# A change to a kernel

A Trainium2 kernel in raw Bass. Each change is traced through the code before it is run; then its result is given, and at the end why.

## The inputs

From the reference program:

~~~python
kernel_name = 'mk_gnn_ffn_d1_gnn_r8_0b0455'
~~~

The reference program's inputs, by name, type and shape:

~~~text
x: float32 [1250, 768]
src: int32 [20000]
dst: int32 [20000]
L0_gnn_W_fc: float32 [64, 64]
L0_gnn_attn_l: float32 [12, 64]
L0_gnn_attn_r: float32 [12, 64]
L0_gnn_W_res: float32 [64, 64]
L0_ffn_gate_w: float32 [32, 768]
L0_ffn_W1: float32 [32, 768, 256]
L0_ffn_b1: float32 [32, 256]
L0_ffn_W2: float32 [32, 256, 256]
L0_ffn_b2: float32 [32, 256]
L0_ffn_W3: float32 [32, 256, 256]
L0_ffn_b3: float32 [32, 256]
L0_ffn_Wl: float32 [32, 256, 768]
L0_ffn_bl: float32 [32, 768]
~~~

## The kernel

This version passes the check below. Parts that the changes do not touch are left out, as marked.

~~~python
from contextlib import ExitStack
import concourse.bass as bass
from concourse import mybir
ALU = mybir.AluOpType
ACT = mybir.ActivationFunctionType
AX = mybir.AxisListType
F32 = mybir.dt.float32
BF16 = mybir.dt.bfloat16
F16 = mybir.dt.float16
I32 = mybir.dt.int32
U32 = mybir.dt.uint32
RMAX = bass.bass_isa.ReduceOp.max
P = 128
SLOPE = 0.2
LN_EPS = 1e-5
WSLOTS = 4
BIAS1 = 4
BT = 4
SLOTS = 16
APB = 10
MAX_RANGE = 60.0
FAR = 8192.0
GROUPS = (0, 43, 60, 74, 86, 96, 105, 113, 121, 129, 136, 142, 149, 155, 157)
class Chain:
    def __init__(self, eng, sem):
        self.eng, self.sem, self.n = eng, sem, 0
    def link(self, ins):
        ins.then_inc(self.sem, 1)
        self.n = self.n + 1
        self.eng.wait_ge(self.sem, self.n)
def at_col(a, i):
    return a[:, i:i + 1] if isinstance(i, int) else a[:, bass.ds(i, 1)]
def at_mid(a, i):
    return a[:, i] if isinstance(i, int) else a[:, bass.ds(i, 1)].squeeze(1)
def run(eng, n, body, chain=None, links=0, first=False):
    n0 = chain.n if chain else 0
    if first:
        body(0, False)
    with eng.Fori(int(first), n - 1) as q:
        if chain:
            chain.n = n0 + q * links
        body(q, False)
    if chain:
        chain.n = n0 + (n - 1) * links
    body(n - 1, True)
def gnn_moe_kernel(nc, x, src, dst, W_fc, attn_l, attn_r, W_res, gate_w,
                   W1, b1, W2, b2, W3, b3, Wl, bl, out, h2_dram, y_dram, res_dram):
    N, F = x.shape
    H, D = attn_l.shape
    E = src.shape[0]
    NX, _, HID = W1.shape
    NT = -(-N // P)
    NP = NT * P
    LAST = N - (NT - 1) * P
    C6 = F // P
    HC = HID // P
    ET = E // P
    EREM = E - ET * P
    NE = ET + 1
    ETP = 160
    ET1 = ETP - P
    D1 = D + 1
    DX = D + 2
    FX = H * DX
    HH = H // 2
    OT = 2 * N // P
    NG = len(GROUPS) - 1
    NB = -(-NE // BT)
    RB = SLOTS // BT
    assert NT == 10 and F == 768 and H == 12 and D == 64 and NX == 32 and HID == 256
    assert GROUPS[-1] == NE and EREM == 32 and NP - N <= P
    h_dram = nc.dram_tensor("edge_rows", (NP, FX), F32, kind="Internal").ap()
    dm_dram = nc.dram_tensor("dst_cols", (NE * P,), BF16, kind="Internal").ap()
    with ExitStack() as ctx:
        def sb(name, shape, dt=F32):
            return ctx.enter_context(nc.sbuf_tensor(name, shape, dt))
        def sem(name):
            return ctx.enter_context(nc.semaphore(name))
        banks = [ctx.enter_context(nc.psum_tensor(f"bank{i}", [P, 512], F32)) for i in range(6)]
        duo = ctx.enter_context(nc.psum_tensor("duo", [P, 2, 512], F32))
# ... lines 81 to 100 left out
        base = xs[:, :].rearrange("p (t f) -> p t f", t=NT)
        hT = hres[:, :].rearrange("p (t c n) -> p t c n", t=NT, c=C6)
        G = ring[:, :].rearrange("p (s h e) -> p s h e", s=SLOTS, h=H)
# ... lines 104 to 112 left out
        gate_n = carve(ring, o, [F], parts=NX)
        bn = carve(ring, o + F, [3, HID], parts=NX)
        o += 2 * F
        bdn = carve(ring, o, [2, P])
        at = carve(ring, o + 2 * P, [C6, 2, 2])
# ... lines 118 to 131 left out
        def bias_bank(t, i):
            return banks[(1 + 2 * (t % 3) + i) % 6][:, 0:F // 2]
# ... lines 134 to 144 left out
        YR = 4
# ... lines 146 to 171 left out
        ident = sb("ident", [P, P])
        ones_f = sb("ones_f", [P, P])
        ones_b = sb("ones_b", [P, P], BF16)
        before = sb("before", [P, P], BF16)
        zeros = sb("zeros", [P, 1])
        iota_p = sb("iota_p", [P, P], F16)
        iota_c = sb("iota_c", [P, 1])
# ... lines 179 to 184 left out
        sd_t = sb("sd_t", [P, 2, ETP])
# ... lines 186 to 189 left out
        fd = sb("fd", [P, ETP])
        dd = sb("dd", [P, ETP])
        first = sb("first", [P, NG])
# ... lines 193 to 205 left out
        red = sb("red", [P, 4])
# ... lines 207 to 241 left out
        (const_ready, const2_ready, pool_chain, dve_chain, edges_zeroed, edges_in, gnnw_zeroed, gnnw_in,
# ... lines 243 to 250 left out
         slots_done, slots_ready, bias_done, base_ready, xg_zeroed, xg_turned, xgT_a, xgT_d,
         l1_done, g1_ready, l2_done, g2_ready, l3_done, z_ready, l4a_done, l4_done, ya_ready,
         yd_ready, gathers_begun, scatters_begun, rank_max_ready, rank_all_ready, flag3_ready,
         extra_step, ex_in_w, ex_in_x, ex_out, sum_ready, out_done) = [sem(n) for n in (
             "const_ready const2_ready pool_chain dve_chain edges_zeroed edges_in gnnw_zeroed gnnw_in "
             "small_in edges_float dmr_ready dm_out edges_turned first_spread first_taken si_ready ndm_ready "
             "bd_turned bd_ready bda_done bda_ready var1_ready sd1_ready h_ready h_turned hT_ready "
             "ft_done ft_ready h_out oht_ready red_ready red_turned top_ready top_spread flag2_ready "
# ... lines 259 to 263 left out
             "slots_done slots_ready bias_done base_ready xg_zeroed xg_turned xgT_a xgT_d "
             "l1_done g1_ready l2_done g2_ready l3_done z_ready l4a_done l4_done ya_ready "
             "yd_ready gathers_begun scatters_begun rank_max_ready rank_all_ready flag3_ready "
             "extra_step ex_in_w ex_in_x ex_out sum_ready out_done").split()]
        x_in = [sem(f"x_in{i}") for i in range(NT)]
        oht_in = [sem(f"oht_in{i}") for i in range(4)]
        g_in = [sem(f"g_in{i}") for i in range(RB)]
        h2_out = [sem(f"h2_out{i}") for i in range(2)]
        w_in = [sem(f"w_in{i}") for i in range(WSLOTS)]
# ... lines 273 to 276 left out
        WE = 3 * NE
        WT = WE + 5 + WH * H
        WEND = W0 + NT * WT
        XS = 58
        X0, XK = XS + 4 * 2 * NT + 5, 20
        OC = [(0, 40), (40, 80), (80, 120), (120, NE)]
        AB = [(a, min(NE, a + APB)) for a in range(0, NE, APB)]
        def group_of(j):
            return [g for g in range(NG) if GROUPS[g] <= j < GROUPS[g + 1]][0]
        def batch(b):
            return range(BT * b, min(NE, BT * b + BT))
        def batch_slots(b):
            k = BT * b % SLOTS
            return slice(k, k + len(batch(b)))
        def gathered(b):
            return sum(16 * len(batch(i)) for i in range(b % RB, b + 1, RB))
        def pair(g, i):
            return banks[2 + 2 * (g % 2) + i][:, 0:HH * D1].rearrange("p (h e) -> p h e", e=D1)
        block = ctx.enter_context(nc.Block())
        def rows(t):
            return LAST if t == NT - 1 else P
        def chunks(a, c):
            n = a.shape[-1] // P
            return a.rearrange("p (q c) -> p c q", c=n)[:, c, :]
        @block.sync
        def _(sp):
            sp.wait_ge(edges_zeroed, 2)
            for k, a in enumerate((src, dst)):
                sp.dma_start(edges[:, k, :], a[0:P * P].rearrange("(t e) -> t e", e=P)).then_inc(edges_in, 16)
                sp.dma_start(edges[0:ET - P, 2 + k, :],
                             a[P * P:ET * P].rearrange("(t e) -> t e", e=P)).then_inc(edges_in, 16)
                sp.dma_start(edges[ET - P:ET - P + 1, 2 + k, 0:EREM],
                             a[ET * P:E].rearrange("(t e) -> t e", t=1)).then_inc(edges_in, 16)
            for t in range(NT):
                sp.dma_start(base[0:rows(t), t, :], x[t * P:t * P + rows(t), :]).then_inc(x_in[t], 16)
            sp.dma_start(base[LAST:P, NT - 1, :], x[0:P - LAST, :]).then_inc(x_in[NT - 1], 16)
            sp.wait_ge(dmr_ready, 1)
            sp.dma_start(dm_dram[0:P * P].rearrange("(t e) -> t e", e=P), dmr[:, 0, :]).then_inc(dm_out, 16)
# ... lines 315 to 324 left out
            def load_expert(e, s):
                for tile, w in ((w1s, W1), (w2s, W2), (w3s, W3), (wls, Wl)):
                    w_e = w[e] if isinstance(e, int) else w[bass.ds(e, 1), :, :].squeeze(0)
                    sp.dma_start(tile[s].rearrange("p c m -> p (c m)"),
                                 w_e.rearrange("(p c) m -> p (c m)", p=P)).then_inc(w_in[s], 16)
# ... lines 330 to 345 left out
            with sp.If(sp.value_load(flags[0:1, 2:3]) > 0):
                with sp.Fori(0, OT) as j:
                    sp.wait_ge(extra_step, j * XK + (X0 + 1))
                    e = sp.snap(sp.value_load(at_col(ov_exi[0:1, :], j)), min_val=0, max_val=NX - 1)
                    for tile, w in ((w1s, W1), (w2s, W2), (w3s, W3), (wls, Wl)):
                        sp.dma_start(tile[0].rearrange("p c m -> p (c m)"),
                                     w[bass.ds(e, 1), :, :].squeeze(0)
                                     .rearrange("(p c) m -> p (c m)", p=P)).then_inc(ex_in_w, 16)
                sp.wait_ge(extra_step, X0 + OT * XK + 1)
            for i in range(2):
                sp.wait_ge(y_out[i], 16 * (NX // 2))
            for t in range(NT + YR - 1):
                if t < NT:
                    if t >= YR:
                        sp.wait_ge(sum_ready, t - YR + 1)
                    sp.dma_start(ypair[t % YR][0:rows(t), :],
                                 y_dram[2 * t * P:2 * (t * P + rows(t)), :]
                                 .rearrange("(p k) f -> p (k f)", k=2)).then_inc(ypair_in[t % YR], 16)
                u = t - (YR - 1)
                if u >= 0:
                    sp.wait_ge(sum_ready, u + 1)
                    sp.dma_start(out[u * P:u * P + rows(u), :], base[0:rows(u), u, :]).then_inc(out_done, 16)
            sp.wait_ge(out_done, 16 * NT)
        @block.gpsimd
        def _(pool):
            g = nc.gpsimd
            ch = Chain(pool, pool_chain)
            g.memset(edges[:, 2, :], 0).then_inc(edges_zeroed, 1)
            g.memset(edges[:, 3, :], N - 1).then_inc(edges_zeroed, 1)
            g.memset(bdn[:, :, :], 0.0).then_inc(gnnw_zeroed, 1)
            g.memset(at[:, :, :, :], 0.0).then_inc(gnnw_zeroed, 1)
            ch.link(g.memset(ident[:, :], 0.0))
            ch.link(g.affine_select(out=ident[:, :], in_=ident[:, :], compare_op=ALU.not_equal, fill=1.0,
                                    base=0, pattern=[[-1, P]], channel_multiplier=1))
            ch.link(g.memset(ones_f[:, :], 1.0))
            ch.link(g.iota(iota_p[:, :], pattern=[[1, P]], base=0, channel_multiplier=0,
                           allow_small_or_imprecise_dtypes=True))
            ch.link(g.iota(iota_c[:, :], pattern=[[0, 1]], base=0, channel_multiplier=1,
                           allow_small_or_imprecise_dtypes=True))
            ch.link(g.memset(zeros[:, :], 0.0))
# ... lines 386 to 394 left out
            ch.link(g.iota(pair_id[:, :], pattern=[[2 * P, NT], [1, 2]], base=1, channel_multiplier=2,
                           allow_small_or_imprecise_dtypes=True))
            ch.link(g.affine_select(out=valid[:, :], in_=ones_f[:, 0:1], compare_op=ALU.is_ge, fill=0.0,
                                    base=LAST - 1, pattern=[[0, 1]], channel_multiplier=-1))
            pool.sem_inc(const2_ready, 1)
            token_bound = pool.to_reg(NP - 1)
            row_bound = pool.to_reg(2 * NP - 1)
            pool.wait_ge(flag2_ready, 1)
            with pool.If(pool.value_load(flags[0:1, 1:2]) < 1):
# ... lines 404 to 430 left out
            def gather(e, b):
                ch.link(g.tensor_copy(gi[b][:, :], at_col(slot_g, e)))
                pool.sem_inc(gathers_begun, 1)
                g.indirect_dma_start(xg[b], None, h2_dram, bass.IndirectOffsetOnAxis(gi[b][:, 0:1], 0),
                                     bounds_check=token_bound, oob_is_err=False).then_inc(xg_in[b], 16)
            def scatter(e, b):
                ch.link(g.tensor_copy(so[b][:, :], at_col(slot_s, e)))
                pool.wait_ge(ya_ready, e + 1)
                pool.wait_ge(yd_ready, e + 1)
                pool.sem_inc(scatters_begun, 1)
                g.indirect_dma_start(y_dram, bass.IndirectOffsetOnAxis(so[b][:, 0:1], 0), ys[b], None,
                                     bounds_check=row_bound, oob_is_err=False).then_inc(y_out[b], 16)
            for s in range(WSLOTS):
                gather(s, s)
            def group(q, last):
                for s in range(WSLOTS):
                    e = q * WSLOTS + s
                    if not last:
                        pool.wait_ge(xg_turned, e + 1)
                        gather(e + WSLOTS, s)
                    pool.wait_ge(y_out[s % 2], q * 32 + 16 * (s // 2))
                    scatter(e, s % 2)
            run(pool, NX // WSLOTS, group, ch, 2 * WSLOTS, first=True)
            pool.wait_ge(flag3_ready, 1)
            with pool.If(pool.value_load(flags[0:1, 2:3]) > 0):
# ... lines 456 to 458 left out
                with pool.Fori(0, OT) as j:
# ... lines 460 to 465 left out
                    g.indirect_dma_start(xg[0], None, h2_dram, bass.IndirectOffsetOnAxis(gi[0][:, 0:1], 0),
                                         bounds_check=token_bound, oob_is_err=False).then_inc(ex_in_x, 16)
                    pool.wait_ge(extra_step, j * XK + (X0 + XK - 1))
                    pool.sem_inc(scatters_begun, 1)
                    g.indirect_dma_start(y_dram, bass.IndirectOffsetOnAxis(so[0][:, 0:1], 0), ys[0], None,
                                         bounds_check=row_bound, oob_is_err=False).then_inc(ex_out, 16)
                    pool.wait_ge(ex_out, j * 16 + 16)
                    pool.sem_inc(extra_step, 2)
        @block.vector
        def _(dve):
# ... lines 476 to 478 left out
            def norm(t, xin, hout, var_ready, sd_ready, done, meanwhile=None):
                for i in range(2):
                    link(v.bn_stats(bns[:, i, :], xin[:, i * F // 2:(i + 1) * F // 2]))
                dve.wait_ge(done, t)
                link(v.bn_aggr(mv[:, :], bns[:, :, :]))
                v.tensor_scalar(ve[:, :], mv[:, 1:2], LN_EPS, None, ALU.add).then_inc(var_ready, 1)
                if meanwhile:
                    meanwhile()
                dve.wait_ge(sd_ready, t + 1)
                link(v.reciprocal(rstd[:, :], sd[:, :]))
                v.tensor_scalar(hout, xin, mv[:, 0:1], rstd[:, 0:1], ALU.subtract, ALU.mult).then_inc(done, 1)
            def norm1(t, meanwhile=None):
                dve.wait_ge(x_in[t], 16 if t < NT - 1 else 32)
                if t >= 2:
                    dve.wait_ge(h_turned, t - 1)
                norm(t, base[:, t], ht[t % 2], var1_ready, sd1_ready, h_ready, meanwhile)
            def compare(k):
                lo, hi = OC[k]
                dve.wait_ge(oht_in[k], 16)
                v.tensor_scalar(ohT[:, lo:hi, :], ohT[:, lo:hi, :], iota_c[:, 0:1], None, ALU.is_equal)\
                    .then_inc(oht_ready, 1)
            dve.wait_ge(edges_in, 16 * 6)
            v.tensor_copy(edges_f[:, 0:2, :], edges[:, 0:2, :]).then_inc(edges_float, 1)
            v.tensor_copy(edges_f[:, 2:4, :], edges[:, 2:4, :]).then_inc(edges_float, 1)
            dve.wait_ge(edges_float, 2)
            link(v.tensor_single_scalar(edges[:, 1:4:2, :], edges[:, 1:4:2, :], P - 1, ALU.bitwise_and))
            v.tensor_copy(dmr[:, :, :], edges[:, 1:4:2, :]).then_inc(dmr_ready, 1)
            dve.wait_ge(edges_turned, 1)
            link(v.tensor_copy(sd_t[:, :, :], banks[0][:, 0:2 * ETP].rearrange("p (k t) -> p k t", k=2)))
            dve.sem_inc(first_taken, 1)
            v.tensor_copy(si[:, :], sd_t[:, 0, :]).then_inc(si_ready, 1)
            dve.wait_ge(const_ready, 1)
            norm1(0)
            dve.wait_ge(bd_turned, 1)
            v.tensor_copy(bd0[:, :, :], banks[0][:, 0:P].rearrange("p (b e) -> p b e", b=2)).then_inc(bd_ready, 1)
            v.tensor_copy(bd1[:, :], banks[0][:, P:2 * P]).then_inc(bd_ready, 1)
            dve.wait_ge(bd_ready, 2)
            v.tensor_copy(bdx[:, :, :].rearrange("p c (b e) -> p c b e", b=2)[:, :, :, 0:D],
                          bd0[:, :, :].unsqueeze(1).broadcast_to([P, C6, 2, D])).then_inc(bda_ready, 1)
            dve.wait_ge(bda_done, 1)
            for b in range(2):
                v.tensor_copy(bdx[:, :, DX * b + D:DX * b + DX],
                              banks[2][:, 0:4 * C6].rearrange("p (c k b) -> p c k b", c=C6, k=2)[:, :, :, b])\
                    .then_inc(bda_ready, 1)
            norm1(1)
            dve.wait_ge(first_spread, 1)
            link(v.tensor_copy(fd[:, :], banks[1][:, 0:ETP]))
            dve.sem_inc(first_taken, 1)
            for g in range(NG):
                ins = v.tensor_copy(first[:, g:g + 1], fd[:, GROUPS[g]:GROUPS[g] + 1])
            link(ins)
            link(v.memset(dd[:, :], 0.0))
            for g in range(NG):
                ins = v.tensor_scalar(dd[:, GROUPS[g]:GROUPS[g + 1]], sd_t[:, 1, GROUPS[g]:GROUPS[g + 1]],
                                      first[:, g:g + 1], None, ALU.subtract)
            link(ins)
            v.tensor_reduce(red[:, 2:3], dd[:, :], AX.X, ALU.max).then_inc(red_ready, 1)
            v.tensor_reduce(red[:, 3:4], dd[:, :], AX.X, ALU.min).then_inc(red_ready, 1)
            norm1(2)
            link(v.tensor_copy(dm_i[:, :], sd_t[:, 1, :]))
            link(v.tensor_single_scalar(dm_i[:, :], dm_i[:, :], P - 1, ALU.bitwise_and))
            link(v.tensor_scalar(ndm[:, :], dm_i[:, :], -1.0, None, ALU.mult))
            link(v.tensor_copy(dst_x[:, :], sd_t[:, 1, :]))
            for a in (ndm, dst_x):
                far = 1.0 if a is ndm else -1.0
                for lo, hi in ((EREM, 2 * EREM), (2 * EREM, P)):
                    v.memset(a[lo:hi, NE - 1:NE], far).then_inc(ndm_ready, 1)
            link(v.tensor_copy(first_i[:, :], first[:, :]))
            link(v.tensor_single_scalar(first_t[:, :], first_i[:, :], 7, ALU.logical_shift_right))
            link(v.tensor_copy(first_tf[:, :], first_t[:, :]))
            link(v.tensor_scalar(first_tf[:, :], first_tf[:, :], float(NT - 2), None, ALU.min))
            link(v.tensor_copy(first_t[:, :], first_tf[:, :]))
            link(v.scalar_tensor_tensor(first_r[:, :], first_tf[:, :], -float(P), first[:, :], ALU.mult, ALU.add))
            link(v.tensor_scalar(m0[:, :], first_r[:, :], iota_c[:, 0:1], None, ALU.is_le))
            link(v.tensor_scalar(m1[:, :], first_r[:, :], iota_c[:, 0:1], None, ALU.is_gt))
            for t in range(3, NT):
                norm1(t)
                if t >= NT - 4:
                    compare(t - (NT - 4))
            dve.wait_ge(small_turned, 1)
            v.tensor_copy(gateT[:, :, :], banks[1][:, 0:C6 * NX].rearrange("p (c n) -> p c n", c=C6))\
                .then_inc(smallT_ready, 1)
            v.tensor_copy(bT[:, :, :, :].rearrange("p k c n -> p (k c n)"),
                          banks[1][:, C6 * NX:C6 * NX + 3 * HC * NX]).then_inc(smallT_ready, 1)
            dve.wait_ge(ft_ready, 2 * NT)
            v.tensor_reduce(red[:, 0:1], ftx[:, :, :, D], AX.XY, ALU.max).then_inc(red_ready, 1)
            v.tensor_reduce(red[:, 1:2], ftx[:, :, :, D], AX.XY, ALU.min).then_inc(red_ready, 1)
            a2 = ftx[:, :, :, D + 1]
            link(v.tensor_copy(a2s[:, :, 0:H], a2))
# ... lines 568 to 589 left out
            def first_tile(g):
                return dve.value_load(first_t[0:1, g:g + 1], min_val=0, max_val=NT - 2)
            def prep(b, k):
# ... lines 593 to 602 left out
                elif k == 1:
                    dve.wait_ge(z_ready2, 3 * b + 1)
                    v.scalar_tensor_tensor(zb, zb, SLOPE, zb, ALU.mult, ALU.max).then_inc(z_ready2, 1)
                elif k == 2:
                    dve.wait_ge(z_ready2, 3 * b + 2)
                    v.tensor_tensor(zb, zb, m_dst[:, js[0]:js[-1] + 1, :], ALU.subtract).then_inc(z_ready2, 1)
            def weigh(j):
                k = j % SLOTS
                v.tensor_tensor(G[:, k, :, 0:D], G[:, k, :, 0:D],
                                G[:, k, :, D:D1].broadcast_to([P, H, D]), ALU.mult).then_inc(mult_done, 1)
            def add_group(g):
                t0 = first_tile(g)
                dve.wait_ge(edge_done, GROUPS[g + 1])
                if g:
                    dve.wait_ge(agg_added, 4 * g)
                for k, m in ((0, m0), (1, m1)):
                    for i in range(2):
                        a = agg4[:, bass.ds(t0 + k, 1), i * HH:(i + 1) * HH, :].squeeze(1)
                        v.scalar_tensor_tensor(a, pair(g, i), m[:, g:g + 1], a, ALU.mult, ALU.add)\
                            .then_inc(agg_added, 1)
            with dve.If(dve.value_load(flags[0:1, 1:2]) < 1):
# ... lines 624 to 632 left out
                def sums(k):
                    lo, hi = AB[k]
                    dve.wait_ge(s_done, k + 1)
                    v.tensor_reduce(s_dst[:, lo:hi, :],
                                    banks[k % 2][:, 0:4 * H * (hi - lo)]
                                    .rearrange("p (t k h) -> p t h k", k=4, h=H)[:, :, :, 0:3], AX.X, ALU.add)\
                        .then_inc(s_read, 1)
# ... lines 640 to 656 left out
                while done < NG:
                    add_group(done)
                    done += 1
                dve.wait_ge(agg_added, 4 * NG)
            with dve.Else():
                dve.wait_ge(h_out, 16 * NT)
                with dve.Fori(0, NT) as t:
# ... lines 664 to 678 left out
                    dve.wait_ge(wide_step, n + 4)
                    v.tensor_scalar(dst_x[:, :], dst_x[:, :], float(P), None, ALU.subtract).then_inc(wide_step, 1)
                    with dve.Fori(0, H) as h:
                        c = n + h * WH + 5
# ... lines 683 to 693 left out
                        dve.wait_ge(wide_step, c + 7)
                        v.tensor_reduce(m_row[:, :], p_row, AX.X, ALU.max).then_inc(wide_step, 1)
                        dve.wait_ge(wide_step, c + 8)
                        v.tensor_scalar(e_row, e_row, m_row[:, 0:1], 0.0, ALU.subtract, ALU.min)\
# ... lines 698 to 714 left out
            def x1_norm(t):
# ... lines 716 to 722 left out
                bt = base[:, t].rearrange("p (h e) -> p h e", e=D)
                v.scalar_tensor_tensor(bt, agg4[:, t, :, 0:D], 0.0, bt, ALU.max, ALU.add).then_inc(x1_ready, 1)
                dve.wait_ge(x1_ready, t + 1)
                if t >= 2:
# ... lines 727 to 730 left out
            def largest(t):
                dve.wait_ge(logits_read, t + 1)
                v.max(mx8[:, t, :], lg[:, t, :]).then_inc(maxed, 1)
                dve.wait_ge(maxed, t + 1)
                v.max_index(ix8[:, t, :], mx8[:, t, :], lg[:, t, :]).then_inc(maxed_index, 1)
# ... lines 736 to 741 left out
            v.tensor_tensor(ex[:, :, :], lg[:, :, :], mx8[:, :, 0:1].broadcast_to([P, NT, NX]), ALU.subtract)\
                .then_inc(ex_lg, 1)
            v.tensor_tensor(ex1[:, :], mx8[:, :, 1], mx8[:, :, 0], ALU.subtract).then_inc(ex_in, 1)
            link(v.tensor_copy(ixf[:, :, :], ix8[:, :, 0:2]))
            for k in range(2):
# ... lines 747 to 772 left out
            for k in range(2):
                link(v.tensor_tensor(rkm[:, :, :], mk[:, :, k, :], rk[:, :, :], ALU.mult))
                link(v.tensor_reduce(rank[:, :, k], rkm[:, :, :], AX.X, ALU.add))
            v.tensor_reduce(rank_max[:, :], rank[:, :, :], AX.XY, ALU.max).then_inc(rank_max_ready, 1)
            for n in range(2 * NT):
                if n >= 4:
# ... lines 779 to 791 left out
            def add_biases(ts):
                for t in ts:
                    dve.wait_ge(bias_done, t + 1)
                    for i in range(2):
                        v.tensor_tensor(base[:, t, i * F // 2:(i + 1) * F // 2],
                                        base[:, t, i * F // 2:(i + 1) * F // 2], bias_bank(t, i), ALU.add)\
                            .then_inc(base_ready, 1)
            add_biases(range(BIAS1))
            def turn(e, b):
                dve.wait_ge(xg_turned, e + 1)
                v.tensor_copy(xgT[b][:, 3:6, :], duo[:, 1, 0:3 * P].rearrange("p (c n) -> p c n", c=3))\
                    .then_inc(xgT_d, 1)
# ... lines 804 to 820 left out
                def then(ins):
                    ins.then_inc(extra_step, 1)
                    step[0] += 1
                    dve.wait_ge(extra_step, step[0])
# ... lines 825 to 891 left out
            for t in range(NT):
                dve.wait_ge(ypair_in[t % YR], 16 * (t // YR + 1))
                for k in range(2):
# ... lines 895 to 898 left out
                    else:
                        ins.then_inc(sum_ready, 1)
        @block.scalar
        def _(act):
            a = nc.scalar
            act.wait_ge(gnnw_zeroed, 2)
            for k, w in enumerate((W_fc, W_res)):
                for b in range(2):
                    act.dma_start(bdn[D * b:D * b + D, k, D * b:D * b + D], w).then_inc(gnnw_in, 16)
            with nc.allow_non_contiguous_dma(reason="attention vectors as columns"):
                for k, w in enumerate((attn_l, attn_r)):
                    for b in range(2):
                        act.dma_start(at[D * b:D * b + D, :, k, b],
                                      w.rearrange("(c b) e -> b e c", b=2)[b]).then_inc(gnnw_in, 16)
            act.dma_start(gate_n[:, :], gate_w).then_inc(small_in, 16)
            for k, w in enumerate((b1, b2, b3)):
                act.dma_start(bn[:, k, :], w).then_inc(small_in, 16)
            act.dma_start(bln[:, :], bl).then_inc(small_in, 16)
            def deviation(t, var_ready, sd_ready):
                act.wait_ge(var_ready, t + 1)
                a.activation(sd[:, :], ve[:, :], ACT.Sqrt).then_inc(sd_ready, 1)
            def turned(t):
                act.wait_ge(h_turned, t + 1)
                for i in range(2):
                    a.activation(hT[:, t, 3 * i:3 * i + 3, :],
                                 duo[:, i, 0:3 * P].rearrange("p (c n) -> p c n", c=3), ACT.Copy)\
                        .then_inc(hT_ready, 1)
            def rows_out(t):
                act.wait_ge(ft_done, t + 1)
                for i in range(2):
                    a.activation(ring[:, t * FX + i * FX // 2:t * FX + (i + 1) * FX // 2],
                                 banks[2 + 2 * (t % 2) + i][:, 0:FX // 2], ACT.Copy).then_inc(ft_ready, 1)
# ... lines 931 to 938 left out
            def one_hot(b):
                if b >= RB:
                    act.wait_ge(edge_done, BT * (b - RB + 1))
                js = batch(b)
                for j in js:
                    a.activation(ohr[:, j % SLOTS, :], iota_p[:, :], ACT.Abs, bias=ndm[:, j:j + 1])\
                        .then_inc(oh_made, 1)
                act.wait_ge(oh_made, js[-1] + 1)
                a.activation(ohr[:, batch_slots(b), :], ohr[:, batch_slots(b), :], ACT.Relu, scale=-1.0,
                             bias=ones_f[:, 0:1]).then_inc(oh_ready, 1)
            def weights(b):
                js = batch(b)
                act.wait_ge(z_ready2, 3 * b + 3)
                a.activation(G[:, batch_slots(b), :, D], z[:, b % 2, 0:len(js), :], ACT.Exp).then_inc(w_ready, 1)
            act.wait_ge(flag2_ready, 1)
            with act.If(act.value_load(flags[0:1, 1:2]) < 1):
                act.wait_ge(ndm_ready, 4)
                for k, (lo, hi) in enumerate(AB):
                    act.wait_ge(s_read, k + 1)
                    a.activation(m_dst[:, lo:hi, :],
# ... lines 959 to 986 left out
            def logits(t):
                act.wait_ge(logits_done, t + 1)
                a.activation(lg[:, t, :], banks[4 + t % 2][:, 0:NX], ACT.Copy).then_inc(logits_read, 1)
# ... lines 990 to 1010 left out
            def turn(e, b):
                act.wait_ge(xg_turned, e + 1)
                a.activation(xgT[b][:, 0:3, :], duo[:, 0, 0:3 * P].rearrange("p (c n) -> p c n", c=3), ACT.Copy)\
                    .then_inc(xgT_a, 1)
            def gelu1(e, b):
                for m in range(HC):
                    act.wait_ge(l1_done, e * 2 + (m + 1))
                    a.activation(hid[0][b][:, m, :], banks[m][:, 0:P], ACT.Gelu,
                                 bias=at_col(bT[:, 0, m, :], e)).then_inc(g1_ready, 1)
# ... lines 1020 to 1049 left out
        @block.tensor
        def _(pe):
            T = nc.tensor
            pe.wait_ge(const_ready, 1)
            pe.wait_ge(edges_float, 2)
            for k in range(2):
                T.transpose(banks[0][:, k * ETP:k * ETP + P], edges_f[:, k, :], ident[:, :])
                ins = T.transpose(banks[0][:, k * ETP + P:(k + 1) * ETP], edges_f[0:ET1, 2 + k, :], ident[0:ET1, 0:ET1])
            ins.then_inc(edges_turned, 1)
            pe.wait_ge(first_taken, 1)
            T.matmul(banks[1][:, 0:ETP], ones_f[0:1, :], sd_t[0:1, 1, :], start=True, stop=True)\
                .then_inc(first_spread, 1)
            pe.wait_ge(gnnw_in, 16 * (4 + 4))
            for k in range(2):
                ins = T.transpose(banks[0][:, k * P:(k + 1) * P], bdn[:, k, :], ident[:, :])
# ... lines 1065 to 1067 left out
            def transposes(tile, done):
                for c in range(C6):
                    ins = T.transpose(duo[:, c // 3, P * (c % 3):P * (c % 3) + P],
                                      tile(c), ident[:, :])
                ins.then_inc(done, 1)
            def turn1(t):
                pe.wait_ge(h_ready, t + 1)
                if t:
                    pe.wait_ge(hT_ready, 2 * t)
                transposes(lambda c: ht[t % 2][:, c * P:(c + 1) * P], h_turned)
            turn1(0)
            pe.wait_ge(bda_ready, 3)
            for t in range(NT):
                if t + 1 < NT:
                    turn1(t + 1)
                pe.wait_ge(hT_ready, 2 * t + 2)
                if t >= 2:
                    pe.wait_ge(ft_ready, 2 * t - 2)
                for c in range(C6):
                    n = 2 * DX * (c % 3)
                    ins = T.matmul(banks[2 + 2 * (t % 2) + c // 3][:, n:n + 2 * DX], hT[:, t, c, :], bdx[:, c, :],
                                   start=True, stop=True)
                ins.then_inc(ft_done, 1)
            pe.wait_ge(small_in, 16 * 5)
            pe.wait_ge(first_taken, 2)
            for c in range(C6):
                T.transpose(banks[1][:, c * NX:(c + 1) * NX], chunks(gate_n[:, :], c), ident[0:NX, 0:NX])
            for k in range(3):
                for c in range(HC):
                    n = (C6 + k * HC + c) * NX
                    ins = T.transpose(banks[1][:, n:n + NX], chunks(bn[:, k, :], c), ident[0:NX, 0:NX])
            ins.then_inc(small_turned, 1)
            pe.wait_ge(red_ready, 4)
            for i in range(4):
                ins = T.transpose(banks[0][0:1, i * P:(i + 1) * P], red[:, i:i + 1], ident[:, :])
            ins.then_inc(red_turned, 1)
            pe.wait_ge(smallT_ready, 2)
            pe.wait_ge(top_ready, 1)
            T.matmul(banks[1][:, 0:1], ones_f[0:1, :], r4[0:1, 0:1], start=True, stop=True).then_inc(top_spread, 1)
            pe.wait_ge(flag2_ready, 1)
            pe.wait_ge(a2s_ready, 1)
# ... lines 1109 to 1136 left out
                def count(i, n, at_start, at_stop):
                    pe.wait_ge(wide_step, n + i * 3 + 2)
                    for k in range(3):
                        m = min(512, NP - 512 * k)
                        ins = T.matmul(banks[k][:, 0:m], ohd, ohs[:, 512 * k:512 * k + m],
                                       start=at_start, stop=at_stop)
                    ins.then_inc(wide_step, 1)
# ... lines 1144 to 1174 left out
            def residual(t):
                if t >= 2:
                    pe.wait_ge(summed, 2 * t - 2)
                for c in range(C6):
                    n = P * (c % 3)
                    ins = T.matmul(banks[2 * (t % 2) + c // 3][:, n:n + P], hT[:, t, c, :], bd1[:, :],
                                   start=True, stop=True)
                ins.then_inc(res_done, 1)
            def turn2(t):
                pe.wait_ge(h2_ready, t + 1)
                if t:
                    pe.wait_ge(h2T_ready, 2 * t)
                transposes(lambda c: chunks(xg[t % 2], c), h2_turned)
# ... lines 1188 to 1219 left out
            def biases(ts):
                for t in ts:
                    if t >= 3:
                        pe.wait_ge(base_ready, 2 * (t - 2))
                    for i in range(2):
                        ins = T.matmul(bias_bank(t, i), gmT[:, t * P:(t + 1) * P],
                                       bln[:, i * F // 2:(i + 1) * F // 2], start=True, stop=True)
                    ins.then_inc(bias_done, 1)
            biases(range(BIAS1))
            pe.wait_ge(base_ready, 2 * BIAS1)
            def turn(e, q, s):
                pe.wait_ge(xg_in[s], q * 16 + 16)
                pe.wait_ge(xgT_a, e)
                pe.wait_ge(xgT_d, e)
                transposes(lambda c: chunks(xg[s], c), xg_turned)
            def layer1(e, s, b, m, q):
                if m == 0:
                    pe.wait_ge(w_in[s], q * 64 + 64)
                    pe.wait_ge(xgT_a, e + 1)
                    pe.wait_ge(xgT_d, e + 1)
                pe.wait_ge(g1_ready, e * 2 + (m - 1) if not isinstance(e, int) or e > 0 else 0)
                for c in range(C6):
                    ins = T.matmul(banks[m][:, 0:P], chunks(w1s[s][:, c, :], m), xgT[b][:, c, :],
                                   start=(c == 0), stop=(c == C6 - 1))
                ins.then_inc(l1_done, 1)
            def layer(w, xin, done):
                for m in range(HC):
                    for c in range(HC):
                        ins = T.matmul(banks[2 + m][:, 0:P], chunks(w[:, c, :], m), xin[:, c, :],
                                       start=(c == 0), stop=(c == HC - 1))
                    ins.then_inc(done, 1)
# ... lines 1251 to 1280 left out
            with pe.If(pe.value_load(flags[0:1, 2:3]) > 0):
# ... lines 1282 to 1285 left out
                with pe.Fori(0, OT) as j:
                    n = j * XK + (X0 + 1)
                    pe.wait_ge(extra_step, n + 2)
                    pe.wait_ge(ex_in_x, j * 16 + 16)
                    transposes(lambda c: chunks(xg[0], c), extra_step)
                    pe.wait_ge(extra_step, n + 5)
                    pe.wait_ge(ex_in_w, j * 64 + 64)
                    for m in range(HC):
                        for c in range(C6):
# ... lines 1295 to 1316 left out
_INS = ['x', 'src', 'dst', 'L0_gnn_W_fc', 'L0_gnn_attn_l', 'L0_gnn_attn_r', 'L0_gnn_W_res', 'L0_ffn_gate_w',
        'L0_ffn_W1', 'L0_ffn_b1', 'L0_ffn_W2', 'L0_ffn_b2', 'L0_ffn_W3', 'L0_ffn_b3', 'L0_ffn_Wl', 'L0_ffn_bl']
def kernel(**inputs):
# ... lines 1320 to 1325 left out
    for name in _INS:
        a = _np.ascontiguousarray(inputs[name])
        arrays[f"in_{name}"] = a
        args.append(nc.dram_tensor(f"in_{name}", a.shape, _mybir.dt.from_np(a.dtype), kind="ExternalInput").ap())
    n, f = inputs['x'].shape
    padded = -(-n // 128) * 128
    out = nc.dram_tensor("out", (n, f), _mybir.dt.float32, kind="ExternalOutput").ap()
    h2 = nc.dram_tensor("h2", (padded, f), _mybir.dt.float32, kind="Internal").ap()
    y = nc.dram_tensor("y", (2 * padded, f), _mybir.dt.float32, kind="Internal").ap()
    res = nc.dram_tensor("res", (padded, f), _mybir.dt.float32, kind="Internal").ap()
# ... lines 1336 to 1339 left out
~~~

## The check

Each version is built for the chip and then run in the instruction-level simulator with its race detector on. The run must end, and the outputs must be finite and agree with the reference within bounds. A version can fail by a data race, a semaphore race, a deadlock, NaN or inf, wrong values, a read of memory that it has not written, or a refusal by the build. The simulator fills memory that was never written with NaN and refuses most reads of bytes that still belong to an earlier tile.

## Change 1, to the kernel above

~~~diff
--- before.py
+++ after.py
@@ -251,7 +251,7 @@
          slots_done, slots_ready, bias_done, base_ready, xg_zeroed, xg_turned, xgT_a, xgT_d,
          l1_done, g1_ready, l2_done, g2_ready, l3_done, z_ready, l4a_done, l4_done, ya_ready,
          yd_ready, gathers_begun, scatters_begun, rank_max_ready, rank_all_ready, flag3_ready,
-         extra_step, ex_in_w, ex_in_x, ex_out, sum_ready, out_done) = [sem(n) for n in (
+         ident_ready, firsts_copied, dd_ready, extra_step, ex_in_w, ex_in_x, ex_out, sum_ready, out_done) = [sem(n) for n in (
              "const_ready const2_ready pool_chain dve_chain edges_zeroed edges_in gnnw_zeroed gnnw_in "
              "small_in edges_float dmr_ready dm_out edges_turned first_spread first_taken si_ready ndm_ready "
              "bd_turned bd_ready bda_done bda_ready var1_ready sd1_ready h_ready h_turned hT_ready "
@@ -264,7 +264,7 @@
              "slots_done slots_ready bias_done base_ready xg_zeroed xg_turned xgT_a xgT_d "
              "l1_done g1_ready l2_done g2_ready l3_done z_ready l4a_done l4_done ya_ready "
              "yd_ready gathers_begun scatters_begun rank_max_ready rank_all_ready flag3_ready "
-             "extra_step ex_in_w ex_in_x ex_out sum_ready out_done").split()]
+             "ident_ready firsts_copied dd_ready extra_step ex_in_w ex_in_x ex_out sum_ready out_done").split()]
         x_in = [sem(f"x_in{i}") for i in range(NT)]
         oht_in = [sem(f"oht_in{i}") for i in range(4)]
         g_in = [sem(f"g_in{i}") for i in range(RB)]
@@ -300,6 +300,9 @@
             return a.rearrange("p (q c) -> p c q", c=n)[:, c, :]
         @block.sync
         def _(sp):
+            def load_x(t):
+                sp.dma_start(base[0:rows(t), t, :], x[t * P:t * P + rows(t), :]).then_inc(x_in[t], 16)
+            load_x(0)
             sp.wait_ge(edges_zeroed, 2)
             for k, a in enumerate((src, dst)):
                 sp.dma_start(edges[:, k, :], a[0:P * P].rearrange("(t e) -> t e", e=P)).then_inc(edges_in, 16)
@@ -307,8 +310,8 @@
                              a[P * P:ET * P].rearrange("(t e) -> t e", e=P)).then_inc(edges_in, 16)
                 sp.dma_start(edges[ET - P:ET - P + 1, 2 + k, 0:EREM],
                              a[ET * P:E].rearrange("(t e) -> t e", t=1)).then_inc(edges_in, 16)
-            for t in range(NT):
-                sp.dma_start(base[0:rows(t), t, :], x[t * P:t * P + rows(t), :]).then_inc(x_in[t], 16)
+            for t in range(1, NT):
+                load_x(t)
             sp.dma_start(base[LAST:P, NT - 1, :], x[0:P - LAST, :]).then_inc(x_in[NT - 1], 16)
             sp.wait_ge(dmr_ready, 1)
             sp.dma_start(dm_dram[0:P * P].rearrange("(t e) -> t e", e=P), dmr[:, 0, :]).then_inc(dm_out, 16)
@@ -370,14 +373,15 @@
         def _(pool):
             g = nc.gpsimd
             ch = Chain(pool, pool_chain)
+            g.memset(at[:, :, :, :], 0.0).then_inc(gnnw_zeroed, 1)
+            g.memset(bdn[:, :, :], 0.0).then_inc(gnnw_zeroed, 1)
             g.memset(edges[:, 2, :], 0).then_inc(edges_zeroed, 1)
             g.memset(edges[:, 3, :], N - 1).then_inc(edges_zeroed, 1)
-            g.memset(bdn[:, :, :], 0.0).then_inc(gnnw_zeroed, 1)
-            g.memset(at[:, :, :, :], 0.0).then_inc(gnnw_zeroed, 1)
+            ch.link(g.memset(ones_f[:, :], 1.0))
             ch.link(g.memset(ident[:, :], 0.0))
             ch.link(g.affine_select(out=ident[:, :], in_=ident[:, :], compare_op=ALU.not_equal, fill=1.0,
                                     base=0, pattern=[[-1, P]], channel_multiplier=1))
-            ch.link(g.memset(ones_f[:, :], 1.0))
+            pool.sem_inc(ident_ready, 1)
             ch.link(g.iota(iota_p[:, :], pattern=[[1, P]], base=0, channel_multiplier=0,
                            allow_small_or_imprecise_dtypes=True))
             ch.link(g.iota(iota_c[:, :], pattern=[[0, 1]], base=0, channel_multiplier=1,
@@ -397,6 +401,14 @@
             ch.link(g.affine_select(out=valid[:, :], in_=ones_f[:, 0:1], compare_op=ALU.is_ge, fill=0.0,
                                     base=LAST - 1, pattern=[[0, 1]], channel_multiplier=-1))
             pool.sem_inc(const2_ready, 1)
+            pool.wait_ge(first_taken, 2)
+            for k in range(NG):
+                g.tensor_copy(first[:, k:k + 1], fd[:, GROUPS[k]:GROUPS[k] + 1]).then_inc(firsts_copied, 1)
+            g.memset(dd[:, NE:ETP], 0.0).then_inc(firsts_copied, 1)
+            pool.wait_ge(firsts_copied, NG + 1)
+            for k in range(NG):
+                g.tensor_scalar(dd[:, GROUPS[k]:GROUPS[k + 1]], sd_t[:, 1, GROUPS[k]:GROUPS[k + 1]],
+                                first[:, k:k + 1], None, ALU.subtract).then_inc(dd_ready, 1)
             token_bound = pool.to_reg(NP - 1)
             row_bound = pool.to_reg(2 * NP - 1)
             pool.wait_ge(flag2_ready, 1)
@@ -497,18 +509,18 @@
                 dve.wait_ge(oht_in[k], 16)
                 v.tensor_scalar(ohT[:, lo:hi, :], ohT[:, lo:hi, :], iota_c[:, 0:1], None, ALU.is_equal)\
                     .then_inc(oht_ready, 1)
+            norm1(0)
             dve.wait_ge(edges_in, 16 * 6)
             v.tensor_copy(edges_f[:, 0:2, :], edges[:, 0:2, :]).then_inc(edges_float, 1)
             v.tensor_copy(edges_f[:, 2:4, :], edges[:, 2:4, :]).then_inc(edges_float, 1)
             dve.wait_ge(edges_float, 2)
             link(v.tensor_single_scalar(edges[:, 1:4:2, :], edges[:, 1:4:2, :], P - 1, ALU.bitwise_and))
             v.tensor_copy(dmr[:, :, :], edges[:, 1:4:2, :]).then_inc(dmr_ready, 1)
+            norm1(1)
             dve.wait_ge(edges_turned, 1)
             link(v.tensor_copy(sd_t[:, :, :], banks[0][:, 0:2 * ETP].rearrange("p (k t) -> p k t", k=2)))
             dve.sem_inc(first_taken, 1)
             v.tensor_copy(si[:, :], sd_t[:, 0, :]).then_inc(si_ready, 1)
-            dve.wait_ge(const_ready, 1)
-            norm1(0)
             dve.wait_ge(bd_turned, 1)
             v.tensor_copy(bd0[:, :, :], banks[0][:, 0:P].rearrange("p (b e) -> p b e", b=2)).then_inc(bd_ready, 1)
             v.tensor_copy(bd1[:, :], banks[0][:, P:2 * P]).then_inc(bd_ready, 1)
@@ -520,20 +532,9 @@
                 v.tensor_copy(bdx[:, :, DX * b + D:DX * b + DX],
                               banks[2][:, 0:4 * C6].rearrange("p (c k b) -> p c k b", c=C6, k=2)[:, :, :, b])\
                     .then_inc(bda_ready, 1)
-            norm1(1)
             dve.wait_ge(first_spread, 1)
             link(v.tensor_copy(fd[:, :], banks[1][:, 0:ETP]))
             dve.sem_inc(first_taken, 1)
-            for g in range(NG):
-                ins = v.tensor_copy(first[:, g:g + 1], fd[:, GROUPS[g]:GROUPS[g] + 1])
-            link(ins)
-            link(v.memset(dd[:, :], 0.0))
-            for g in range(NG):
-                ins = v.tensor_scalar(dd[:, GROUPS[g]:GROUPS[g + 1]], sd_t[:, 1, GROUPS[g]:GROUPS[g + 1]],
-                                      first[:, g:g + 1], None, ALU.subtract)
-            link(ins)
-            v.tensor_reduce(red[:, 2:3], dd[:, :], AX.X, ALU.max).then_inc(red_ready, 1)
-            v.tensor_reduce(red[:, 3:4], dd[:, :], AX.X, ALU.min).then_inc(red_ready, 1)
             norm1(2)
             link(v.tensor_copy(dm_i[:, :], sd_t[:, 1, :]))
             link(v.tensor_single_scalar(dm_i[:, :], dm_i[:, :], P - 1, ALU.bitwise_and))
@@ -543,6 +544,15 @@
                 far = 1.0 if a is ndm else -1.0
                 for lo, hi in ((EREM, 2 * EREM), (2 * EREM, P)):
                     v.memset(a[lo:hi, NE - 1:NE], far).then_inc(ndm_ready, 1)
+            for t in range(3, NT):
+                norm1(t)
+                if t == NT - 2:
+                    dve.wait_ge(const_ready, 1)
+                    compare(0)
+            compare(1)
+            dve.wait_ge(dd_ready, NG)
+            v.tensor_reduce(red[:, 2:3], dd[:, :], AX.X, ALU.max).then_inc(red_ready, 1)
+            v.tensor_reduce(red[:, 3:4], dd[:, :], AX.X, ALU.min).then_inc(red_ready, 1)
             link(v.tensor_copy(first_i[:, :], first[:, :]))
             link(v.tensor_single_scalar(first_t[:, :], first_i[:, :], 7, ALU.logical_shift_right))
             link(v.tensor_copy(first_tf[:, :], first_t[:, :]))
@@ -551,15 +561,13 @@
             link(v.scalar_tensor_tensor(first_r[:, :], first_tf[:, :], -float(P), first[:, :], ALU.mult, ALU.add))
             link(v.tensor_scalar(m0[:, :], first_r[:, :], iota_c[:, 0:1], None, ALU.is_le))
             link(v.tensor_scalar(m1[:, :], first_r[:, :], iota_c[:, 0:1], None, ALU.is_gt))
-            for t in range(3, NT):
-                norm1(t)
-                if t >= NT - 4:
-                    compare(t - (NT - 4))
+            compare(2)
             dve.wait_ge(small_turned, 1)
             v.tensor_copy(gateT[:, :, :], banks[1][:, 0:C6 * NX].rearrange("p (c n) -> p c n", c=C6))\
                 .then_inc(smallT_ready, 1)
             v.tensor_copy(bT[:, :, :, :].rearrange("p k c n -> p (k c n)"),
                           banks[1][:, C6 * NX:C6 * NX + 3 * HC * NX]).then_inc(smallT_ready, 1)
+            compare(3)
             dve.wait_ge(ft_ready, 2 * NT)
             v.tensor_reduce(red[:, 0:1], ftx[:, :, :, D], AX.XY, ALU.max).then_inc(red_ready, 1)
             v.tensor_reduce(red[:, 1:2], ftx[:, :, :, D], AX.XY, ALU.min).then_inc(red_ready, 1)
@@ -902,14 +910,14 @@
         def _(act):
             a = nc.scalar
             act.wait_ge(gnnw_zeroed, 2)
-            for k, w in enumerate((W_fc, W_res)):
-                for b in range(2):
-                    act.dma_start(bdn[D * b:D * b + D, k, D * b:D * b + D], w).then_inc(gnnw_in, 16)
             with nc.allow_non_contiguous_dma(reason="attention vectors as columns"):
                 for k, w in enumerate((attn_l, attn_r)):
                     for b in range(2):
                         act.dma_start(at[D * b:D * b + D, :, k, b],
                                       w.rearrange("(c b) e -> b e c", b=2)[b]).then_inc(gnnw_in, 16)
+            for k, w in enumerate((W_fc, W_res)):
+                for b in range(2):
+                    act.dma_start(bdn[D * b:D * b + D, k, D * b:D * b + D], w).then_inc(gnnw_in, 16)
             act.dma_start(gate_n[:, :], gate_w).then_inc(small_in, 16)
             for k, w in enumerate((b1, b2, b3)):
                 act.dma_start(bn[:, k, :], w).then_inc(small_in, 16)
@@ -950,6 +958,7 @@
                 js = batch(b)
                 act.wait_ge(z_ready2, 3 * b + 3)
                 a.activation(G[:, batch_slots(b), :, D], z[:, b % 2, 0:len(js), :], ACT.Exp).then_inc(w_ready, 1)
+            act.wait_ge(const_ready, 1)
             act.wait_ge(flag2_ready, 1)
             with act.If(act.value_load(flags[0:1, 1:2]) < 1):
                 act.wait_ge(ndm_ready, 4)
@@ -1050,7 +1059,7 @@
         @block.tensor
         def _(pe):
             T = nc.tensor
-            pe.wait_ge(const_ready, 1)
+            pe.wait_ge(ident_ready, 1)
             pe.wait_ge(edges_float, 2)
             for k in range(2):
                 T.transpose(banks[0][:, k * ETP:k * ETP + P], edges_f[:, k, :], ident[:, :])
@@ -1080,6 +1089,16 @@
             for t in range(NT):
                 if t + 1 < NT:
                     turn1(t + 1)
+                if t == 6:
+                    pe.wait_ge(small_in, 16 * 5)
+                    pe.wait_ge(first_taken, 2)
+                    for c in range(C6):
+                        T.transpose(banks[1][:, c * NX:(c + 1) * NX], chunks(gate_n[:, :], c), ident[0:NX, 0:NX])
+                    for k in range(3):
+                        for c in range(HC):
+                            n = (C6 + k * HC + c) * NX
+                            ins = T.transpose(banks[1][:, n:n + NX], chunks(bn[:, k, :], c), ident[0:NX, 0:NX])
+                    ins.then_inc(small_turned, 1)
                 pe.wait_ge(hT_ready, 2 * t + 2)
                 if t >= 2:
                     pe.wait_ge(ft_ready, 2 * t - 2)
@@ -1088,15 +1107,6 @@
                     ins = T.matmul(banks[2 + 2 * (t % 2) + c // 3][:, n:n + 2 * DX], hT[:, t, c, :], bdx[:, c, :],
                                    start=True, stop=True)
                 ins.then_inc(ft_done, 1)
-            pe.wait_ge(small_in, 16 * 5)
-            pe.wait_ge(first_taken, 2)
-            for c in range(C6):
-                T.transpose(banks[1][:, c * NX:(c + 1) * NX], chunks(gate_n[:, :], c), ident[0:NX, 0:NX])
-            for k in range(3):
-                for c in range(HC):
-                    n = (C6 + k * HC + c) * NX
-                    ins = T.transpose(banks[1][:, n:n + NX], chunks(bn[:, k, :], c), ident[0:NX, 0:NX])
-            ins.then_inc(small_turned, 1)
             pe.wait_ge(red_ready, 4)
             for i in range(4):
                 ins = T.transpose(banks[0][0:1, i * P:(i + 1) * P], red[:, i:i + 1], ident[:, :])
~~~

### Trace

1. The diff's hunks, in order.
- `ident_ready`, `firsts_copied`, `dd_ready` join the tuple and the name string.
- sync: `load_x(0)` is issued before the `edges_zeroed` wait; tiles 1..9 stay after the edge DMAs.
- gpsimd: the zeroing memsets are reordered; `ones_f` is set before `ident`; `ident_ready` is raised after `ident`.
- gpsimd: `first` and `dd` are now built here, after `first_taken` 2.
- vector: `norm1(0)` and `norm1(1)` move up; the `first`/`dd` code goes; the reduces into `red[:, 2:4]` move after `compare(1)`; the `const_ready` wait moves to t = 8; the compares are spread out.
- scalar: the `at` DMAs go before the `bdn` DMAs; a `const_ready` wait is added before `flag2_ready`.
- tensor: the first wait is `ident_ready`; the `gate_n`/`bn` transposes into `banks[1]` move to t = 6.

2. Names and strings. Both lists insert the three names in the same order before `extra_step`, so the unpacking agrees. The Trainium skill (Architecture) gives 256 hardware semaphores, the count on the core, of which some are reserved. The printed names and small lists come to roughly 150 with allowance for the unseen lines, so three more look affordable, though the exact total is not printed.

3. `load_x(0)` early. It writes `base[0:128, 0, :]`, part of `xs`. Could `edges` share those bytes? The earlier code already let the x loads fly beside the edge loads, with no wait between them. `x_in[0]` still receives one 16 and `x_in[9]` two, matching `16 if t < NT - 1 else 32`.

4. gpsimd start. `gnnw_zeroed` still receives 2 and `edges_zeroed` 2, each consumed at 2. The PE's first reads are `ident` and then `ones_f[0:1, :]`. Both were linked (waited on by Pool through `pool_chain`) before `pool.sem_inc(ident_ready, 1)`, `ones_f` being first in the chain. That order makes the `ones_f` matmul safe without `const_ready`.

5. Do other PE reads of constants lose their order? The PE reaches the later part through `pe.wait_ge(red_ready, 4)`. The DVE raises all four counts after `dve.wait_ge(const_ready, 1)` at t = 8, so the order is transitive. On ScalarE, `one_hot` reads `iota_p` and `ones_f`; it is run after the new `act.wait_ge(const_ready, 1)`. The printed `deviation`, `turned` and `rows_out` name no Pool constant.

6. DVE reads before `const_ready`. `norm1` uses `base`, `bns`, `mv`, `ve`, `sd`, `rstd`, `ht`. The edge code uses literals and `edges`, read after the `edges_in` wait; `bdx`, `fd`, `dm_i`, `ndm`, `dst_x` use literals and DVE or PE data. The first `iota_c` reader is `compare(0)`, right after the wait. `m0`/`m1` come later.

7. Pool's new block. `GROUPS[-1]` = 157 = `NE`, `NG` = 14, `ETP` = 160. Fourteen copies plus one memset give `firsts_copied` 15, and the wait is `NG + 1` = 15. Groups: k = 0 covers columns 0:43, k = 6 covers 105:113, k = 13 covers 155:157; the memset covers 157:160. Every `dd` column is written once, with no overlap. `fd` was linked before the second `dve.sem_inc(first_taken, 1)`, and `sd_t` before the first, so both are visible at 2.

8. Does the DVE see the memset of `dd[:, 157:160]` and `first`? `dd_ready` counts only the 14 subtractions. Each was issued after Pool's wait for all 15 earlier completions, so `dd_ready` 14 implies them. The Trainium skill's GPSIMD page warns that consecutive Pool instructions need a semaphore for cross-core reads; here a wait is present anyway. Operands are fp32 SBUF with a [P, 1] scalar and no PSUM, so GpSimd may take them. The loop uses `k`, so `g = nc.gpsimd` is not shadowed.

9. Does Pool stall something by waiting for `first_taken` 2 before `flag2_ready`? The DVE reaches 2 via `bd_turned`, `bda_done`, `first_spread`. Those need `ident`, `gnnw_in`, edges and DVE work, all produced before Pool's wait. Closed on the printed lines; lines 386 to 394 are left out.

10. Moved `norm1(1)`. It waits `sd1_ready` 2 from ScalarE. The PE's `turn1(0)` now sits behind `first_taken` 1, which the DVE raises after `norm1(1)`. If ScalarE ran `turned(0)` before `deviation(1)`, a cycle would form: `h_turned` needs the PE, the PE needs `first_taken`, the DVE needs `sd1_ready`. If ScalarE takes `deviation(1)` first, no cycle exists. The calls are in lines 931 to 938, left out, so no fault follows from the printed lines.

11. norm buffers back to back. `norm1(1)` rewrites `bns`, whose reader `bn_aggr` was linked. It rewrites `mv` after `dve.wait_ge(done, t)`, that is, `h_ready` 1. `ve` is rewritten after `sd1_ready` 1 was waited on, and `rstd` after the same `h_ready` 1. `ht[1]` is a different slot; `norm1(2)` waits `h_turned` 1 before reusing slot 0. Whether `ht` shares bytes with `edges` or `edges_f` lies in left-out lines, so no overlap is shown.

12. `norm1(2)` and the PE. `turn1(0)` needs `h_ready` 1 and precedes `bda_ready` 3, and the DVE raised `bda_ready` before `fd`. `norm1(2)`'s wait is met. Afterwards `norm1(9)` waits `h_turned` 8, from `turn1(7)`, issued at t = 6 before the moved transposes.

13. The moved transposes at t = 6. They wait `small_in` 80 (gate, three biases, `bln`: five DMAs) and `first_taken` 2, which the DVE raised before `norm1(2)`. They write `banks[1]`, columns 0 to (6 + 6)·32 = 384. The last reader of `banks[1]` was the `fd` copy, covered by `first_taken` 2. At that time ScalarE reads `banks[2..5]` and `duo`, and the DVE touches no `banks[1]` before `small_turned`. No bank collision. The later `top_spread` matmul into `banks[1]` still waits `smallT_ready` 2.

14. `red_ready`. The two reduces now follow `dd_ready`; the PE's only printed wait is 4. The PE then writes `banks[0]`, whose readers `bd0`/`bd1` ended before `bda_ready` was raised.

15. Compares. Order 0, 1, 2, 3 is kept, each after `oht_in[k]` 16, so `oht_ready` means the same slice. `compare(3)` follows the two `smallT` copies; `small_turned` does not depend on any compare. `m_dst` and the rest come later still.

16. ScalarE DMA swap. All eight GNN DMAs add to `gnnw_in`, and the PE waits for the total 128, so their order is free. Zeroing of both targets is waited on first.

17. Weighing. Every removed wait has a printed replacement, and each new count matches its increments. The riskiest new access is the DVE's reduce over `dd` after Pool builds it, closed by `pool.wait_ge(firsts_copied, NG + 1)` with `dve.wait_ge(dd_ready, NG)`. The remaining doubt is the unseen ScalarE call order of step 10, where a hang would be the first failure. The forecast is a pass.

Verdict before the run: it passes the check (chance of passing: 82 in 100).

### Result

The version passed the check. It also gave the right result on a Trainium2 chip.

## Why change 1 passed

A near version failed with a data race:

~~~text
RaceCondition: Single-core race (core 0)
READ(iota_c) without proper synchronization with prior op WRITE(iota_c) which is Pool instruction #14, but this READ is only synchronized with Pool instructions through #12.
Prior Instruction I-307 :  PL Iota wait:S[pool_chain]>=4 out=[dt.float32@iota_c_set:[[1, 128], [1, 1]]] pattern=[[0, 1]] base=0 channel_multiplier=1  update:S[pool_chain]++1
[cut]
~~~

From that version to this one:

~~~diff
--- before.py
+++ after.py
@@ -548,8 +548,8 @@
                 norm1(t)
                 if t == NT - 2:
+                    dve.wait_ge(const_ready, 1)
                     compare(0)
             compare(1)
             dve.wait_ge(dd_ready, NG)
-            dve.wait_ge(const_ready, 1)
             v.tensor_reduce(red[:, 2:3], dd[:, :], AX.X, ALU.max).then_inc(red_ready, 1)
             v.tensor_reduce(red[:, 3:4], dd[:, :], AX.X, ALU.min).then_inc(red_ready, 1)
~~~

The riskiest spot is `iota_c`. Before the change the vector engine waited for `const_ready` ahead of `norm1(0)`, so every later reader was covered. The change removes that wait and gives the PE only `ident_ready`, which Pool raises before the link that writes `iota_c`. Reaching `compare(0)` through PE results therefore proves nothing about `iota_c`. The line that keeps it right is `dve.wait_ge(const_ready, 1)`, directly before `compare(0)` at `t == NT - 2`.

The near version had that wait only after `compare(1)` and `dve.wait_ge(dd_ready, NG)`. Its `compare(0)` and `compare(1)` read `iota_c[:, 0:1]` before that wait. The message says so: the write is Pool instruction #14, while the read is synchronized only through #12. Counting printed Pool instructions, four unlinked memsets, then `ones_f`, `ident`, `affine_select`, `iota_p` and `iota_c`, the `iota_c` iota is the fifth link, which agrees with its `wait:S[pool_chain]>=4`. The printed part of the message does not name the reading instruction; the only differing line moves the wait across `compare(0)` and `compare(1)`, and `compare(0)` is the first of the two to read `iota_c`.

The rule comes from the message and the code: a reader on another engine needs a wait that implies the writer's completion. The Trainium skill (Architecture) likewise says engines synchronize only through semaphores.

The trace in hindsight. Step 6 decided it: "The first `iota_c` reader is `compare(0)`, right after the wait." Step 17 named another access, `dd`, as riskiest; that one is closed, but the near failure was on `iota_c`.

Step 5's sentence "The DVE raises all four counts after `dve.wait_ge(const_ready, 1)`" holds, since the `red[:, 2:4]` and `red[:, 0:2]` reduces all come later. 

The pass settles step 10's doubt about ScalarE order in the left-out lines: no cycle exists. Steps 2, 9 and 11 also rested on left-out lines; the simulator and the chip run raised no fault there.

To carry over. When a change replaces one broad readiness wait by an earlier, narrower one, list every constant the broad wait covered and find, for each engine, a wait covering it before its first read.
